# A change to a kernel

A Trainium2 kernel in raw Bass. Each change is traced through the code before it is run; then its result is given, and at the end why.

## The inputs

From the reference program:

~~~python
kernel_name = 'mk_macaron_d1_jaxref_r8_10ed35'
~~~

The reference program's inputs, by name, type and shape:

~~~text
L0_attn_x: float32 [8, 512, 128]
L0_attn_ln_w: float32 [128]
L0_attn_ln_b: float32 [128]
L0_attn_tmk: float32 [128]
L0_attn_tmv: float32 [128]
L0_attn_tmr: float32 [128]
L0_attn_decay_w: float32 [128]
L0_attn_Wk: float32 [128, 128]
L0_attn_Wv: float32 [128, 128]
L0_attn_Wr: float32 [128, 128]
L0_attn_Wo: float32 [128, 128]
L0_ffn_wf: float32 [128, 128]
L0_ffn_uf: float32 [128, 128]
L0_ffn_bf: float32 [128]
L0_ffn_wi: float32 [128, 128]
L0_ffn_ui: float32 [128, 128]
L0_ffn_bi: float32 [128]
L0_ffn_wc: float32 [128, 128]
L0_ffn_uc: float32 [128, 128]
L0_ffn_bc: float32 [128]
L0_ffn_wo: float32 [128, 128]
L0_ffn_uo: float32 [128, 128]
L0_ffn_bo: float32 [128]
L0_ffn_in_c: float32 [128]
~~~

## The kernel

This version passes the check below.

~~~python
from contextlib import ExitStack
import concourse.bass as bass
from concourse import mybir
F32 = mybir.dt.float32
F32R = mybir.dt.float32r
ALU = mybir.AluOpType
ACT = mybir.ActivationFunctionType
P = 128
T = 8
N = 512
NT = N // P
HALF = N // 2
EPS = 1e-5
WEIGHTS = ["wi", "wc", "wf", "wo", "ui", "uc", "uf", "uo", "Wk", "Wv", "Wr", "Wo"]
VECTORS = ["bi", "bc", "bf", "bo", "in_c", "decay_w", "ln_w", "ln_b", "tmk", "tmv", "tmr"]
GATES = 3
def macaron_kernel(nc, x, out, weights, vectors):
    ctx = ExitStack()
    with ctx:
        def sb(name, shape, dt=F32):
            return ctx.enter_context(nc.sbuf_tensor(name, shape, dt))
        def sem(name):
            return ctx.enter_context(nc.semaphore(name))
        X = sb("X", [P, T, NT, P])
        H = sb("H", [P, T, N])
        w_t = sb("w_t", [P, len(WEIGHTS), P])
        wx_hi, wx_lo = sb("wx_hi", [P, 4, P], F32R), sb("wx_lo", [P, 4, P], F32R)
        wc_hi, wc_lo = sb("wc_hi", [P, 4, P], F32R), sb("wc_lo", [P, 4, P], F32R)
        mix = sb("mix", [P, 6, P])
        mix_hi, mix_lo = sb("mix_hi", [P, 6, P], F32R), sb("mix_lo", [P, 6, P], F32R)
        v_cols = sb("v_cols", [P, len(VECTORS)])
        tm_cols = sb("tm_cols", [P, 6])
        decay = sb("decay", [P, 1])
        start_bias = sb("start_bias", [P, GATES])
        ident = sb("ident", [P, P])
        minus_half = sb("minus_half", [P, NT])
        bn = sb("bn", [P, 3, 2, NT, 6])
        mv = sb("mv", [P, 3, 2, NT, 2])
        sc = sb("sc", [P, 3, 2, 8, NT])
        y_rows = sb("y_rows", [P, 2, NT, P])
        x_hi, x_lo = sb("x_hi", [P, T, N], F32R), sb("x_lo", [P, T, N], F32R)
        gate = sb("gate", [P, GATES, N])
        ig, fc, c = sb("ig", [P, N]), sb("fc", [P, N]), sb("c", [P, N])
        c_hi, c_lo = sb("c_hi", [P, N], F32R), sb("c_lo", [P, N], F32R)
        x1 = sb("x1", [P, 2, NT, P])
        z_rows = sb("z_rows", [P, 2, NT, P])
        res = sb("res", [P, 2, NT, P])
        a = sb("a", [P, N])
        a_hi, a_lo = sb("a_hi", [P, 2, N + 2], F32R), sb("a_lo", [P, 2, N + 2], F32R)
        k_sb, kv, s_sb = sb("k_sb", [P, N]), sb("kv", [P, N]), sb("s_sb", [P, N])
        r_sb, ro = sb("r_sb", [P, N]), sb("ro", [P, N])
        bank = [ctx.enter_context(nc.psum_tensor(f"bank{i}", [P, N], F32)) for i in range(8)]
        ps_t0 = bank[0:2]
        ps_t = bank[0]
        ps_h = bank[1:8] + bank[5:6]
        ps_half = [bank[2:5], bank[5:8]]
        ps_k, ps_v, ps_r, ps_o = bank[1], bank[2], bank[3], bank[4]
        ps_gate = bank[5:8]
        ps_last = bank[1:5] + bank[0:1] + bank[5:8]
        S = {}
        def s(name):
            if name not in S:
                S[name] = sem(name)
            return S[name]
        V = {n: v_cols[:, i:i + 1] for i, n in enumerate(VECTORS)}
        gate_bias = [V["bi"], V["bc"], V["bf"]]
        def bias(t, g):
            return start_bias[:, g:g + 1] if isinstance(t, int) and t == 0 else gate_bias[g]
        gate_fn = [ACT.Sigmoid, ACT.Tanh, ACT.Sigmoid]
        def wait(eng, name, value):
            if isinstance(value, int) and value <= 0:
                return
            eng.wait_ge(s(name), value)
        def run_slots(eng, slot, first, loop_from, loop_to, last):
            for i in range(first, loop_from):
                slot(i, i % 2)
            if loop_to > loop_from:
                assert (loop_to - loop_from) % 2 == 0 and loop_from % 2 == 0
                if LOOPS:
                    with eng.Fori(loop_from, loop_to - 1, 2) as i:
                        slot(i, 0)
                        slot(i + 1, 1)
                else:
                    for i in range(loop_from, loop_to):
                        slot(i, i % 2)
            for i in range(loop_to, last):
                slot(i, i % 2)
        def flat(tile):
            return tile.rearrange("p n d -> p (n d)")
        block = ctx.enter_context(nc.Block())
        def load_weights(eng, group):
            eng.dma_start(w_t[:, 4 * group:4 * group + 4], weights[:, 4 * group:4 * group + 4]).then_inc(s(f"w{group}_loaded"), 16)
        @block.sync
        def _(sp):
            sp.dma_start(X[:, 0], x[0]).then_inc(s("x0_loaded"), 16)
            load_weights(sp, 0)
            sp.dma_start(X[:, 1], x[1]).then_inc(s("x1_loaded"), 16)
            for t in range(2, T):
                sp.dma_start(X[:, t], x[t]).then_inc(s(f"x{t}_loaded"), 16)
            load_weights(sp, 2)
            for t in range(T):
                sp.wait_ge(s("out_ready"), t + 1)
                sp.dma_start(out[t], X[:, t]).then_inc(s("stored"), 16)
            sp.wait_ge(s("stored"), 16 * T)
        @block.scalar
        def _(act):
            sc_e = nc.scalar
            act.dma_start(v_cols[:], vectors).then_inc(s("v_loaded"), 16)
            load_weights(act, 1)
            def normalise(dst, src, ln, par, scale_at, bias_at, done, tiles=range(NT)):
                for n in tiles:
                    i = sc_e.activation(dst[:, n], src[:, n], ACT.Identity,
                                        scale=sc[:, ln, par, scale_at, n:n + 1], bias=sc[:, ln, par, bias_at, n:n + 1])
                if n == NT - 1 or done == "y2":
                    i.then_inc(s(done), 1)
            act.wait_ge(s("v_loaded"), 16)
            sc_e.activation(decay[:], V["decay_w"], ACT.Sigmoid).then_inc(s("decay_ready"), 1)
            act.wait_ge(s("w1_loaded"), 16)
            sc_e.activation(flat(wc_hi[:]), flat(w_t[:, 4:8]), ACT.Copy).then_inc(s("wc_hi"), 1)
            def y0(t, par, tiles=range(NT)):
                if isinstance(t, int) and t >= T:
                    return
                wait(act, "sc0", t + 1)
                wait(act, "t0", t - 1)
                normalise(y_rows[:, par], X[:, t], 0, par, 1, 3, "y0", tiles)
            def hi0(t, par):
                if isinstance(t, int) and t >= T:
                    return
                wait(act, "t0", t + 1)
                sc_e.activation(x_hi[:, t], ps_t0[par][:], ACT.Copy).then_inc(s("x0_hi"), 1)
            y0(0, 0)
            hi0(0, 0)
            y0(1, 1)
            hi0(1, 1)
            act.wait_ge(s("start_bias"), 1)
            def slot0(t, par):
                for hf in range(2):
                    cols = slice(hf * HALF, (hf + 1) * HALF)
                    for g in range(GATES):
                        wait(act, f"gate1_mm{hf}", GATES * t + g + 1)
                        wait(act, f"ig1_{hf}" if g < 2 else f"fc1_{hf}", t)
                        sc_e.activation(gate[:, g, cols], ps_half[hf][g][:, :HALF], gate_fn[g],
                                        bias=bias(t, g)).then_inc(s(f"gate1_{hf}"), 1)
                    if isinstance(t, int) and t == 0:
                        if hf == 1:
                            y0(2, 0)
                            y0(3, 1)
                            hi0(2, 0)
                    else:
                        if hf == 0:
                            hi0(t + 2, par)
                        y0(t + 3, 1 - par, range(2 * hf, 2 * hf + 2))
            run_slots(act, slot0, 0, 2, T - 4, T)
            def tanh1(t):
                wait(act, "h1_mm", t + 1)
                sc_e.activation(H[:, t], ps_h[t][:], ACT.Tanh, bias=V["bo"]).then_inc(s("h1"), 1)
            def z1(t, par, tiles=range(NT)):
                wait(act, "sc1", t + 1)
                wait(act, "t1", t - 1)
                normalise(z_rows[:, par], x1[:, par], 1, par, 1, 3, "z1", tiles)
            def a1(t, par):
                wait(act, "t1", t + 1)
                wait(act, "a_lo", t)
                wait(act, "r_mm", t - 1)
                ps = ps_t if isinstance(t, int) and t == 0 else ps_r
                sc_e.activation(a[:], ps[:], ACT.Identity, scale=V["ln_w"], bias=V["ln_b"]).then_inc(s("a"), 1)
                sc_e.activation(a_hi[:, par, 2:], ps[:], ACT.Identity, scale=V["ln_w"], bias=V["ln_b"]).then_inc(s("a_hi"), 1)
            for t in range(4):
                tanh1(t)
            z1(0, 0)
            tanh1(4)
            a1(0, 0)
            tanh1(5)
            def slot1(t, par):
                tp, qpar = t - 1, 1 - par
                now = not (isinstance(t, int) and t >= T)
                nxt = not (isinstance(t, int) and t + 1 >= T)
                before = not (isinstance(t, int) and t < 1)
                if nxt and before:
                    z1(t + 1, qpar, range(NT // 2))
                if now:
                    wait(act, "k_mm", t + 1)
                    wait(act, "kv", t)
                    sc_e.activation(k_sb[:], ps_k[:], ACT.Copy).then_inc(s("k"), 1)
                if nxt:
                    z1(t + 1, qpar, range(NT // 2, NT) if before else range(NT))
                if before:
                    wait(act, "sc2", tp + 1)
                    wait(act, "t2", tp - 1)
                    normalise(y_rows[:, qpar], X[:, tp], 2, qpar, 1, 3, "y2", range(NT) if now else range(NT // 2))
                if now:
                    wait(act, "r_mm", t + 1)
                    wait(act, "ro", t)
                    sc_e.activation(r_sb[:], ps_r[:], ACT.Sigmoid).then_inc(s("r"), 1)
                if not before:
                    tanh1(6)
                if before:
                    wait(act, "t2", tp + 1)
                    sc_e.activation(x_hi[:, tp], ps_t[:], ACT.Copy).then_inc(s("x2_hi"), 1)
                if nxt:
                    a1(t + 1, qpar)
                if before:
                    for g in range(GATES):
                        wait(act, "gate2_mm", GATES * tp + g + 1)
                        wait(act, "ig2" if g < 2 else "fc2", tp)
                        sc_e.activation(gate[:, g], ps_gate[g][:], gate_fn[g],
                                        bias=bias(tp, g)).then_inc(s("gate2"), 1)
                if not before:
                    tanh1(7)
            run_slots(act, slot1, 0, 2, 6, T + 1)
            for t in range(T):
                wait(act, "h2_mm", t + 1)
                sc_e.activation(H[:, t], ps_last[t][:], ACT.Tanh, bias=V["bo"]).then_inc(s("h2"), 1)
        @block.gpsimd
        def _(pool):
            g_e = nc.gpsimd
            g_e.memset(ident[:], 0.0).then_inc(s("pool_init"), 1)
            g_e.memset(minus_half[:], -0.5).then_inc(s("pool_init"), 1)
            pool.wait_ge(s("pool_init"), 2)
            g_e.affine_select(out=ident[:], in_=ident[:], compare_op=ALU.not_equal, fill=1.0,
                              base=0, pattern=[[-1, P]], channel_multiplier=1).then_inc(s("ident_ready"), 1)
            def chain(ops, own, t, done_at):
                for n, op in enumerate(ops):
                    i = op()
                    if n + 1 in done_at:
                        i.then_inc(s(done_at[n + 1]), 1)
                        if n + 1 < len(ops):
                            wait(pool, done_at[n + 1], t + 1)
                    else:
                        i.then_inc(s(own), 1)
                        wait(pool, own, (len(ops) - len(done_at)) * t + n + 1 - sum(d <= n for d in done_at))
            def scalars(ln, t, par, own, done, used):
                mean, var = mv[:, ln, par, :, 0], mv[:, ln, par, :, 1]
                q = [sc[:, ln, par, i] for i in range(8)]
                wait(pool, used, t - 1)
                by, plus = (1.0 + EPS, EPS * EPS) if ln == 1 else (1.0, EPS)
                ops = [
                    lambda: g_e.tensor_scalar(q[0], var, by, plus, ALU.mult, ALU.add),
                    lambda: g_e.tensor_tensor(q[1], q[0], minus_half[:], ALU.pow),
                    lambda: g_e.tensor_scalar(q[2], mean, -1.0, 0.0, ALU.mult, ALU.add),
                    lambda: g_e.tensor_tensor(q[3], q[2], q[1], ALU.mult),
                ]
                if ln == 1:
                    ops += [
                        lambda: g_e.tensor_scalar(q[4], var, 1.0, EPS, ALU.mult, ALU.add),
                        lambda: g_e.tensor_tensor(q[7], q[4], minus_half[:], ALU.pow),
                        lambda: g_e.tensor_tensor(q[6], q[2], q[7], ALU.mult),
                        lambda: g_e.tensor_scalar(q[5], q[7], 1.0, 1.0, ALU.mult, ALU.add),
                    ]
                chain(ops, own, t, {4: done, 8: "sc1b"} if ln == 1 else {4: done})
            def sc0(t, par):
                if isinstance(t, int) and t >= T:
                    return
                wait(pool, "mv0", t + 1)
                scalars(0, t, par, "own0", "sc0", "y0")
            for t in range(3):
                sc0(t, t % 2)
            def mix_part(t):
                if t in (1, 2, 3):
                    j = t - 1
                    for prev in range(2):
                        i = g_e.tensor_scalar(mix[:, 2 * j + prev], w_t[:, 8 + j], tm_cols[:, 2 * j + prev:2 * j + prev + 1],
                                              0.0, ALU.mult, ALU.add)
                    if j == 2:
                        i.then_inc(s("mix_ready"), 1)
                if t == 5:
                    g_e.tensor_scalar(flat(mix_hi[:]), flat(mix[:]), 1.0, 0.0, ALU.mult, ALU.add).then_inc(s("mix_hi"), 1)
                if t == 6:
                    pool.wait_ge(s("mix_hi"), 1)
                    g_e.tensor_tensor(flat(mix_lo[:]), flat(mix[:]), flat(mix_hi[:]).bitcast(F32), ALU.subtract).then_inc(s("mix_lo"), 1)
            pool.wait_ge(s("w2_loaded"), 16)
            pool.wait_ge(s("tm_ready"), 1)
            def slot0(t, par):
                if t == 5:
                    pool.wait_ge(s("mix_ready"), 1)
                for hf in range(2):
                    cols = slice(hf * HALF, (hf + 1) * HALF)
                    wait(pool, f"gate1_{hf}", GATES * t + 2)
                    wait(pool, f"c1_{hf}", t)
                    g_e.tensor_tensor(ig[:, cols], gate[:, 0, cols], gate[:, 1, cols],
                                      ALU.mult).then_inc(s(f"ig1_{hf}"), 1)
                    if hf == 0 and t == 0:
                        sc0(3, 1)
                    if hf == (1 if t == 0 else 0):
                        sc0(t + 4, par)
                mix_part(t)
            run_slots(pool, slot0, 0, 2, 2, T)
            def res1(t, par):
                wait(pool, "sc1b", t + 1)
                wait(pool, "x2", t - 1)
                for n in range(NT):
                    i = g_e.tensor_scalar(res[:, par, n], x1[:, par, n], sc[:, 1, par, 5, n:n + 1],
                                          sc[:, 1, par, 6, n:n + 1], ALU.mult, ALU.add)
                i.then_inc(s("res1"), 1)
            def sc1(t, par):
                wait(pool, "mv1", t + 1)
                scalars(1, t, par, "own1", "sc1", "z1")
            sc1(0, 0)
            res1(0, 0)
            sc1(1, 1)
            def slot1(t, par):
                tp, qpar = t - 1, 1 - par
                nxt = not (isinstance(t, int) and t + 1 >= T)
                nxt2 = not (isinstance(t, int) and t + 2 >= T)
                before = not (isinstance(t, int) and t < 1)
                if before:
                    wait(pool, "mv2", tp + 1)
                    scalars(2, tp, qpar, "own2", "sc2", "y2")
                if isinstance(t, int) and t == T:
                    wait(pool, "sc2", T)
                    wait(pool, "t2", tp - 1)
                    for n in range(NT // 2, NT):
                        i = g_e.tensor_scalar(y_rows[:, qpar, n], X[:, tp, n], sc[:, 2, qpar, 1, n:n + 1],
                                              sc[:, 2, qpar, 3, n:n + 1], ALU.mult, ALU.add)
                    i.then_inc(s("y2_rest"), 1)
                if nxt:
                    res1(t + 1, qpar)
                if nxt2:
                    sc1(t + 2, par)
                if before and not (isinstance(t, int) and tp >= T - 2):
                    wait(pool, "gate2", GATES * tp + 2)
                    wait(pool, "c2", tp)
                    g_e.tensor_tensor(ig[:], gate[:, 0], gate[:, 1], ALU.mult).then_inc(s("ig2"), 1)
            run_slots(pool, slot1, 0, 2, 6, T + 1)
        @block.vector
        def _(dve):
            v_e = nc.vector
            def stats(src, ln, t, par, own, done, used):
                wait(dve, used, t - 1)
                for n in range(NT):
                    i = v_e.bn_stats(bn[:, ln, par, n], src[:, n])
                i.then_inc(s(own), 1)
                wait(dve, own, t + 1)
                for n in range(NT):
                    i = v_e.bn_aggr(mv[:, ln, par, n], bn[:, ln, par, n])
                i.then_inc(s(done), 1)
            def bn_part(src, ln, par, n, own):
                i = v_e.bn_stats(bn[:, ln, par, n], src[:, n])
                if n == NT - 1:
                    i.then_inc(s(own), 1)
            def aggregate_part(ln, par, n, done):
                i = v_e.bn_aggr(mv[:, ln, par, n], bn[:, ln, par, n])
                if n == NT - 1:
                    i.then_inc(s(done), 1)
            def stats0(t, par):
                if isinstance(t, int) and t >= T:
                    return
                wait(dve, f"x{t}_loaded", 16)
                stats(X[:, t], 0, t, par, "bn0", "mv0", "sc0")
            def lo0(t, par):
                if isinstance(t, int) and t >= T:
                    return
                wait(dve, "x0_hi", t + 1)
                v_e.tensor_tensor(x_lo[:, t], ps_t0[par][:], x_hi[:, t].bitcast(F32),
                                  ALU.subtract).then_inc(s("x0_lo"), 1)
            v_e.memset(ig[:], 0.0)
            v_e.memset(a_hi[:, :, 0:2].bitcast(F32), 0.0)
            v_e.memset(a_lo[:, :, 0:2].bitcast(F32), 0.0).then_inc(s("pad_ready"), 1)
            stats0(0, 0)
            stats0(1, 1)
            dve.wait_ge(s("v_loaded"), 16)
            dve.wait_ge(s("w0_loaded"), 16)
            v_e.tensor_copy(flat(wx_hi[:]), flat(w_t[:, 0:4])).then_inc(s("wx_hi"), 1)
            dve.wait_ge(s("wx_hi"), 1)
            v_e.tensor_tensor(flat(wx_lo[:]), flat(w_t[:, 0:4]), flat(wx_hi[:]).bitcast(F32), ALU.subtract).then_inc(s("wx_ready"), 1)
            dve.wait_ge(s("wc_hi"), 1)
            v_e.tensor_tensor(flat(wc_lo[:]), flat(w_t[:, 4:8]), flat(wc_hi[:]).bitcast(F32), ALU.subtract).then_inc(s("wc_ready"), 1)
            for j, name in enumerate(("tmk", "tmv", "tmr")):
                v_e.tensor_copy(tm_cols[:, 2 * j:2 * j + 1], V[name])
                i = v_e.tensor_scalar(tm_cols[:, 2 * j + 1:2 * j + 2], V[name], -1.0, 1.0, ALU.mult, ALU.add)
            i.then_inc(s("tm_ready"), 1)
            stats0(2, 0)
            dve.wait_ge(s("start_mm"), 1)
            v_e.tensor_tensor(start_bias[:], ps_t0[1][:, 0:GATES], v_cols[:, 0:GATES], ALU.add).then_inc(s("start_bias"), 1)
            lo0(0, 0)
            stats0(3, 1)
            lo0(1, 1)
            stats0(4, 0)
            def forget(t, cols):
                if isinstance(t, int) and t == 0:
                    return v_e.tensor_scalar(fc[:, cols], gate[:, 2, cols], V["in_c"], 0.0, ALU.mult, ALU.add)
                return v_e.tensor_tensor(fc[:, cols], gate[:, 2, cols], c[:, cols], ALU.mult)
            def slot0(t, par):
                ahead = not (isinstance(t, int) and t + 5 >= T)
                for hf in range(2):
                    cols = slice(hf * HALF, (hf + 1) * HALF)
                    def between(n):
                        if ahead and hf == 0:
                            bn_part(X[:, t + 5], 0, 1 - par, n, "bn0")
                        elif ahead and n < 2:
                            wait(dve, "sc0", t + 4)
                            aggregate_part(0, 1 - par, 2 * n, "mv0")
                            aggregate_part(0, 1 - par, 2 * n + 1, "mv0")
                    if ahead:
                        if hf == 0:
                            wait(dve, f"x{t + 5}_loaded", 16)
                        else:
                            wait(dve, "bn0", t + 6)
                    wait(dve, f"gate1_{hf}", GATES * (t + 1))
                    forget(t, cols).then_inc(s(f"fc1_{hf}"), 1)
                    between(0)
                    wait(dve, f"fc1_{hf}", t + 1)
                    wait(dve, f"ig1_{hf}", t + 1)
                    v_e.tensor_tensor(c[:, cols], fc[:, cols], ig[:, cols], ALU.add).then_inc(s(f"c1_{hf}"), 1)
                    between(1)
                    wait(dve, f"c1_{hf}", t + 1)
                    v_e.tensor_copy(c_hi[:, cols], c[:, cols]).then_inc(s(f"c1_hi{hf}"), 1)
                    between(2)
                    wait(dve, f"c1_hi{hf}", t + 1)
                    v_e.tensor_tensor(c_lo[:, cols], c[:, cols], c_hi[:, cols].bitcast(F32),
                                      ALU.subtract).then_inc(s(f"c1_lo{hf}"), 1)
                    between(3)
                    if hf == 0 and not (isinstance(t, int) and t == 0):
                        lo0(t + 2, par)
                if isinstance(t, int) and t == 0:
                    lo0(2, 0)
            run_slots(dve, slot0, 0, 2, 2, T)
            def front1(t, par):
                wait(dve, "th", t + 1)
                wait(dve, "res1", t - 1)
                wait(dve, "z1", t - 1)
                v_e.scalar_tensor_tensor(out=flat(x1[:, par]), in0=ps_t[:], scalar=0.5, in1=flat(X[:, t]),
                                         op0=ALU.mult, op1=ALU.add).then_inc(s("x1"), 1)
            def stats1(t, par):
                wait(dve, "x1", t + 1)
                stats(x1[:, par], 1, t, par, "bn1", "mv1", "sc1b")
            def low_a(t, par):
                wait(dve, "a_hi", t + 1)
                wait(dve, "r_mm", t - 1)
                v_e.tensor_tensor(a_lo[:, par, 2:], a[:], a_hi[:, par, 2:].bitcast(F32), ALU.subtract).then_inc(s("a_lo"), 1)
            front1(0, 0)
            stats1(0, 0)
            front1(1, 1)
            stats1(1, 1)
            low_a(0, 0)
            def c_new(t):
                wait(dve, "fc2", t + 1)
                wait(dve, "ig2", t + 1)
                v_e.tensor_tensor(c[:], fc[:], ig[:], ALU.add).then_inc(s("c2"), 1)
            def c_high(t):
                wait(dve, "c2", t + 1)
                if isinstance(t, int) and t == 0:
                    wait(dve, "h1_mm", T)
                v_e.tensor_copy(c_hi[:], c[:]).then_inc(s("c2_hi"), 1)
            def c_rest(t):
                wait(dve, "c2_hi", t + 1)
                v_e.tensor_tensor(c_lo[:], c[:], c_hi[:].bitcast(F32), ALU.subtract).then_inc(s("c2_lo"), 1)
            def slot1(t, par):
                tp, qpar = t - 1, 1 - par
                now = not (isinstance(t, int) and t >= T)
                nxt = not (isinstance(t, int) and t + 1 >= T)
                nxt2 = not (isinstance(t, int) and t + 2 >= T)
                before = not (isinstance(t, int) and t < 1)
                before2 = not (isinstance(t, int) and t < 2)
                if before2:
                    c_new(t - 2)
                    c_high(t - 2)
                    if not now:
                        c_rest(t - 2)
                if now:
                    wait(dve, "k", t + 1)
                    wait(dve, "v_mm", t + 1)
                    v_e.tensor_tensor(kv[:], ps_v[:], k_sb[:], ALU.mult).then_inc(s("kv"), 1)
                    wait(dve, "kv", t + 1)
                    wait(dve, "o_mm", t)
                    v_e.tensor_tensor_scan(s_sb[:], decay[:, 0:1].to_broadcast([P, N]), kv[:], 0.0,
                                           ALU.mult, ALU.add).then_inc(s("scan"), 1)
                    if before2:
                        c_rest(t - 2)
                if nxt2:
                    front1(t + 2, par)
                    stats1(t + 2, par)
                if now:
                    wait(dve, "o_mm", t + 1)
                    wait(dve, "r", t + 1)
                    wait(dve, "t3", t)
                    v_e.tensor_tensor(ro[:], ps_o[:], r_sb[:], ALU.mult).then_inc(s("ro"), 1)
                if before:
                    wait(dve, "x2_hi", tp + 1)
                    v_e.tensor_tensor(x_lo[:, tp], ps_t[:], x_hi[:, tp].bitcast(F32), ALU.subtract).then_inc(s("x2_lo"), 1)
                if nxt:
                    low_a(t + 1, qpar)
                if now:
                    wait(dve, "t3", t + 1)
                    wait(dve, "res1", t + 1)
                    v_e.tensor_tensor(flat(X[:, t]), ps_o[:], flat(res[:, par]), ALU.add).then_inc(s("x2"), 1)
                    wait(dve, "sc2", t - 1)
                    wait(dve, "x2", t + 1)
                    for n in range(NT):
                        bn_part(X[:, t], 2, par, n, "bn2")
                    wait(dve, "bn2", t + 1)
                    for n in range(NT):
                        aggregate_part(2, par, n, "mv2")
                if before:
                    if isinstance(t, int) and tp >= T - 2:
                        wait(dve, "gate2", GATES * tp + 2)
                        v_e.tensor_tensor(ig[:], gate[:, 0], gate[:, 1], ALU.mult).then_inc(s("ig2"), 1)
                    wait(dve, "gate2", GATES * (tp + 1))
                    forget(tp, slice(0, N)).then_inc(s("fc2"), 1)
            run_slots(dve, slot1, 0, 2, 6, T + 1)
            c_new(T - 1)
            c_high(T - 1)
            c_rest(T - 1)
            for t in range(T):
                wait(dve, "th2", t + 1)
                v_e.scalar_tensor_tensor(out=flat(X[:, t]), in0=ps_last[t][:], scalar=0.5, in1=flat(X[:, t]),
                                         op0=ALU.mult, op1=ALU.add).then_inc(s("out_ready"), 1)
        @block.tensor
        def _(pe):
            t_e = nc.tensor
            def product3(dst, w_hi, w_lo, r_hi, r_lo, start, stop):
                t_e.matmul(dst, w_hi, r_hi, start=start, stop=False)
                t_e.matmul(dst, w_lo, r_hi, start=False, stop=False)
                return t_e.matmul(dst, w_hi, r_lo, start=False, stop=stop)
            def transpose4(dst, src):
                for n in range(NT):
                    i = t_e.transpose(dst[:, n * P:(n + 1) * P], src[:, n], ident[:])
                return i
            pe.wait_ge(s("ident_ready"), 1)
            def t0(t, par):
                if isinstance(t, int) and t >= T:
                    return
                wait(pe, "y0", t + 1)
                wait(pe, "x0_lo", t - 1)
                if isinstance(t, int) and t == 1:
                    wait(pe, "start_bias", 1)
                transpose4(ps_t0[par], y_rows[:, par]).then_inc(s("t0"), 1)
            pe.wait_ge(s("pad_ready"), 1)
            for n in range(4):
                t_e.matmul(ps_half[1][2][:], ident[:], ig[:], start=True, stop=True)
            t0(0, 0)
            pe.wait_ge(s("w1_loaded"), 16)
            pe.wait_ge(s("v_loaded"), 16)
            for g in range(GATES):
                i = t_e.matmul(ps_t0[1][:, g:g + 1], w_t[:, 4 + g], V["in_c"], start=True, stop=True)
            i.then_inc(s("start_mm"), 1)
            t_e.matmul(ps_half[1][2][:], ident[:], ig[:], start=True, stop=True)
            t0(1, 1)
            pe.wait_ge(s("wx_ready"), 1)
            def slot0(t, par):
                wait(pe, "x0_lo", t + 1)
                first = isinstance(t, int) and t == 0
                for hf in range(2):
                    cols = slice(hf * HALF, (hf + 1) * HALF)
                    for g in range(GATES):
                        wait(pe, f"gate1_{hf}", GATES * (t - 1) + g + 1 if not isinstance(t, int) or t else 0)
                        i = product3(ps_half[hf][g][:, :HALF], wx_hi[:, g], wx_lo[:, g], x_hi[:, t, cols], x_lo[:, t, cols],
                                     True, first)
                        if isinstance(t, int) and t == 1 and hf == 0 and g == GATES - 1:
                            t0(2, 0)
                        if first:
                            i.then_inc(s(f"gate1_mm{hf}"), 1)
                    wait(pe, f"c1_lo{hf}", t)
                    for g in range(0 if first else GATES):
                        product3(ps_half[hf][g][:, :HALF], wc_hi[:, g], wc_lo[:, g], c_hi[:, cols], c_lo[:, cols],
                                 False, True).then_inc(s(f"gate1_mm{hf}"), 1)
                    if hf == 0 and not first:
                        t0(t + 2, par)
                if first:
                    pe.wait_ge(s("wc_ready"), 1)
            run_slots(pe, slot0, 0, 2, T - 2, T)
            def out1_x(t):
                if t == T - 1:
                    wait(pe, "h1", t - 2)
                product3(ps_h[t][:], wx_hi[:, 3], wx_lo[:, 3], x_hi[:, t], x_lo[:, t], True, False)
            def out1_c(t):
                product3(ps_h[t][:], wc_hi[:, 3], wc_lo[:, 3], c_hi[:], c_lo[:], False, True).then_inc(s("h1_mm"), 1)
            def th(t):
                wait(pe, "h1", t + 1)
                if isinstance(t, int) and t < 4:
                    wait(pe, "x1", t)
                    if t == 2:
                        wait(pe, "a_hi", 1)
                else:
                    wait(pe, "x2_lo", t - 3)
                transpose4(ps_t, H[:, t].rearrange("p (n d) -> p n d", n=NT)).then_inc(s("th"), 1)
            pe.wait_ge(s("gate1_0"), GATES * T)
            for t in range(3):
                out1_x(t)
            pe.wait_ge(s("c1_lo0"), T)
            pe.wait_ge(s("c1_lo1"), T)
            out1_c(0)
            out1_c(1)
            th(0)
            out1_c(2)
            th(1)
            pe.wait_ge(s("gate1_1"), GATES * T)
            for t in range(3, 6):
                out1_x(t)
                out1_c(t)
            def t1(t, par):
                wait(pe, "z1", t + 1)
                if isinstance(t, int) and t == 0:
                    wait(pe, "x1", 2)
                else:
                    wait(pe, "r", t)
                ps = ps_t if isinstance(t, int) and t == 0 else ps_r
                transpose4(ps, z_rows[:, par]).then_inc(s("t1"), 1)
            def mixed(dst, j, par, done):
                row, prev = slice(2, N + 2), slice(1, N + 1)
                product3(dst, mix_hi[:, 2 * j], mix_lo[:, 2 * j], a_hi[:, par, row], a_lo[:, par, row], True, False)
                product3(dst, mix_hi[:, 2 * j + 1], mix_lo[:, 2 * j + 1], a_hi[:, par, prev], a_lo[:, par, prev],
                         False, True).then_inc(s(done), 1)
            t1(0, 0)
            pe.wait_ge(s("pad_ready"), 1)
            pe.wait_ge(s("mix_lo"), 1)
            th(2)
            pe.wait_ge(s("h1"), 4)
            def attention_rows(t):
                wait(pe, "ro", t + 1)
                transpose4(ps_o, ro.rearrange("p (n d) -> p n d", n=NT)).then_inc(s("t3"), 1)
            def slot1(t, par):
                tp, qpar = t - 1, 1 - par
                now = not (isinstance(t, int) and t >= T)
                nxt = not (isinstance(t, int) and t + 1 >= T)
                nxt2 = not (isinstance(t, int) and t + 2 >= T)
                before = not (isinstance(t, int) and t < 1)
                if now:
                    wait(pe, "a_lo", t + 1)
                    wait(pe, "k", t)
                    mixed(ps_k[:], 0, par, "k_mm")
                    wait(pe, "kv", t)
                    mixed(ps_v[:], 1, par, "v_mm")
                    mixed(ps_r[:], 2, par, "r_mm")
                    if isinstance(t, int) and t == 0:
                        out1_x(6)
                    elif nxt2:
                        th(t + 2)
                    wait(pe, "scan", t + 1)
                    wait(pe, "x2", t)
                    t_e.matmul(ps_o[:], w_t[:, 11], s_sb[:], start=True, stop=True).then_inc(s("o_mm"), 1)
                if before:
                    if not now:
                        for n in range(3):
                            out2_x(n)
                    wait(pe, "y2", tp + 1)
                    if not now:
                        wait(pe, "y2_rest", 1)
                    if nxt2:
                        wait(pe, "x1", t + 3)
                    else:
                        wait(pe, "x2_lo", tp)
                    transpose4(ps_t, y_rows[:, qpar]).then_inc(s("t2"), 1)
                    if not now:
                        out2_x(3)
                if nxt:
                    t1(t + 1, qpar)
                if isinstance(t, int) and t == 0:
                    out1_c(6)
                if before:
                    wait(pe, "c2_lo", tp)
                    for g in range(0 if isinstance(t, int) and tp == 0 else GATES):
                        if isinstance(t, int) and t == T - 1 and g == 1:
                            attention_rows(t)
                        wait(pe, "gate2", GATES * (tp - 1) + g + 1 if not isinstance(t, int) or tp else 0)
                        product3(ps_gate[g][:], wc_hi[:, g], wc_lo[:, g], c_hi[:], c_lo[:], True, False)
                if now and not (isinstance(t, int) and t == T - 1):
                    attention_rows(t)
                if isinstance(t, int) and t == 0:
                    out1_x(7)
                    out1_c(7)
                if before:
                    wait(pe, "x2_lo", tp + 1)
                    for g in range(GATES):
                        product3(ps_gate[g][:], wx_hi[:, g], wx_lo[:, g], x_hi[:, tp], x_lo[:, tp],
                                 isinstance(t, int) and tp == 0, True)\
                            .then_inc(s("gate2_mm"), 1)
            def out2_x(t):
                product3(ps_last[t][:], wx_hi[:, 3], wx_lo[:, 3], x_hi[:, t], x_lo[:, t], True, False)
            run_slots(pe, slot1, 0, 2, 6, T + 1)
            out2_x(4)
            for g in range(GATES):
                wait(pe, "gate2", GATES * (T - 1) + g + 1)
                out2_x(5 + g)
            def out2_c(t, parts):
                if 0 in parts:
                    t_e.matmul(ps_last[t][:], wc_hi[:, 3], c_hi[:], start=False, stop=False)
                    t_e.matmul(ps_last[t][:], wc_lo[:, 3], c_hi[:], start=False, stop=False)
                if 1 in parts:
                    t_e.matmul(ps_last[t][:], wc_hi[:, 3], c_lo[:], start=False, stop=True).then_inc(s("h2_mm"), 1)
            pe.wait_ge(s("c2_hi"), T)
            out2_c(0, [0])
            out2_c(1, [0])
            pe.wait_ge(s("c2_lo"), T)
            out2_c(0, [1])
            out2_c(1, [1])
            for t in range(T):
                if t + 2 < T:
                    out2_c(t + 2, [0, 1])
                wait(pe, "h2", t + 1)
                transpose4(ps_last[t], H[:, t].rearrange("p (n d) -> p n d", n=NT)).then_inc(s("th2"), 1)
LOOPS = False
_WEIGHTS = {"wi": "L0_ffn_wi", "wc": "L0_ffn_wc", "wf": "L0_ffn_wf", "wo": "L0_ffn_wo",
            "ui": "L0_ffn_ui", "uc": "L0_ffn_uc", "uf": "L0_ffn_uf", "uo": "L0_ffn_uo",
            "Wk": "L0_attn_Wk", "Wv": "L0_attn_Wv", "Wr": "L0_attn_Wr", "Wo": "L0_attn_Wo"}
_VECTORS = {"bi": "L0_ffn_bi", "bc": "L0_ffn_bc", "bf": "L0_ffn_bf", "bo": "L0_ffn_bo", "in_c": "L0_ffn_in_c",
            "decay_w": "L0_attn_decay_w", "ln_w": "L0_attn_ln_w", "ln_b": "L0_attn_ln_b",
            "tmk": "L0_attn_tmk", "tmv": "L0_attn_tmv", "tmr": "L0_attn_tmr"}
def kernel(**inputs):
    import numpy as np
    import concourse.bacc as bacc
    from concourse.bass_utils import run_bass_kernel_spmd
    nc = bacc.Bacc("TRN2", target_bir_lowering=False, num_devices=1)
    arrays = {}
    def dram(name, array):
        arrays[name] = np.ascontiguousarray(array)
        return nc.dram_tensor(name, arrays[name].shape, mybir.dt.from_np(arrays[name].dtype), kind="ExternalInput").ap()
    x = dram("x", inputs["L0_attn_x"].reshape(T, NT, P, P).transpose(0, 2, 1, 3))
    weights = dram("weights", np.stack([inputs[_WEIGHTS[k]] for k in WEIGHTS]).transpose(2, 0, 1))
    vectors = dram("vectors", np.stack([inputs[_VECTORS[k]] for k in VECTORS], axis=1))
    out = nc.dram_tensor("out", (T, P, NT, P), F32, kind="ExternalOutput").ap()
    macaron_kernel(nc, x, out, weights, vectors)
    r = run_bass_kernel_spmd(nc, [arrays], core_ids=[0])
    return np.ascontiguousarray(r.results[0]["out"].transpose(0, 2, 1, 3)).reshape(T, N, P)
~~~

## The check

Each version is built for the chip and then run in the instruction-level simulator with its race detector on. The run must end, and the outputs must be finite and agree with the reference within bounds. A version can fail by a data race, a semaphore race, a deadlock, NaN or inf, wrong values, a read of memory that it has not written, or a refusal by the build. The simulator fills memory that was never written with NaN and refuses most reads of bytes that still belong to an earlier tile.

## Change 1, to the kernel above

~~~diff
--- before.py
+++ after.py
@@ -107,11 +107,11 @@
             sc_e = nc.scalar
             act.dma_start(v_cols[:], vectors).then_inc(s("v_loaded"), 16)
             load_weights(act, 1)
-            def normalise(dst, src, ln, par, scale_at, bias_at, done, tiles=range(NT)):
+            def normalise(dst, src, ln, par, scale_at, bias_at, done, tiles=range(NT), shared=False):
                 for n in tiles:
                     i = sc_e.activation(dst[:, n], src[:, n], ACT.Identity,
                                         scale=sc[:, ln, par, scale_at, n:n + 1], bias=sc[:, ln, par, bias_at, n:n + 1])
-                if n == NT - 1 or done == "y2":
+                if n == NT - 1 or shared:
                     i.then_inc(s(done), 1)
             act.wait_ge(s("v_loaded"), 16)
             sc_e.activation(decay[:], V["decay_w"], ACT.Sigmoid).then_inc(s("decay_ready"), 1)
@@ -122,16 +122,15 @@
                     return
                 wait(act, "sc0", t + 1)
                 wait(act, "t0", t - 1)
-                normalise(y_rows[:, par], X[:, t], 0, par, 1, 3, "y0", tiles)
+                normalise(y_rows[:, par], X[:, t], 0, par, 1, 3, "y0", tiles, shared=isinstance(t, int) and t == 0)
             def hi0(t, par):
                 if isinstance(t, int) and t >= T:
                     return
                 wait(act, "t0", t + 1)
                 sc_e.activation(x_hi[:, t], ps_t0[par][:], ACT.Copy).then_inc(s("x0_hi"), 1)
-            y0(0, 0)
+            y0(0, 0, range(NT // 2))
             hi0(0, 0)
             y0(1, 1)
-            hi0(1, 1)
             act.wait_ge(s("start_bias"), 1)
             def slot0(t, par):
                 for hf in range(2):
@@ -142,7 +141,9 @@
                         sc_e.activation(gate[:, g, cols], ps_half[hf][g][:, :HALF], gate_fn[g],
                                         bias=bias(t, g)).then_inc(s(f"gate1_{hf}"), 1)
                     if isinstance(t, int) and t == 0:
-                        if hf == 1:
+                        if hf == 0:
+                            hi0(1, 1)
+                        else:
                             y0(2, 0)
                             y0(3, 1)
                             hi0(2, 0)
@@ -157,17 +158,19 @@
             def z1(t, par, tiles=range(NT)):
                 wait(act, "sc1", t + 1)
                 wait(act, "t1", t - 1)
-                normalise(z_rows[:, par], x1[:, par], 1, par, 1, 3, "z1", tiles)
+                normalise(z_rows[:, par], x1[:, par], 1, par, 1, 3, "z1", tiles, shared=isinstance(t, int) and t == 0)
             def a1(t, par):
                 wait(act, "t1", t + 1)
                 wait(act, "a_lo", t)
                 wait(act, "r_mm", t - 1)
                 ps = ps_t if isinstance(t, int) and t == 0 else ps_r
                 sc_e.activation(a[:], ps[:], ACT.Identity, scale=V["ln_w"], bias=V["ln_b"]).then_inc(s("a"), 1)
+                if isinstance(t, int) and t == 0:
+                    return
                 sc_e.activation(a_hi[:, par, 2:], ps[:], ACT.Identity, scale=V["ln_w"], bias=V["ln_b"]).then_inc(s("a_hi"), 1)
             for t in range(4):
                 tanh1(t)
-            z1(0, 0)
+            z1(0, 0, range(NT // 2))
             tanh1(4)
             a1(0, 0)
             tanh1(5)
@@ -187,7 +190,8 @@
                 if before:
                     wait(act, "sc2", tp + 1)
                     wait(act, "t2", tp - 1)
-                    normalise(y_rows[:, qpar], X[:, tp], 2, qpar, 1, 3, "y2", range(NT) if now else range(NT // 2))
+                    normalise(y_rows[:, qpar], X[:, tp], 2, qpar, 1, 3, "y2", range(NT) if now else range(NT // 2),
+                              shared=not now)
                 if now:
                     wait(act, "r_mm", t + 1)
                     wait(act, "ro", t)
@@ -347,6 +351,11 @@
                     return
                 wait(dve, f"x{t}_loaded", 16)
                 stats(X[:, t], 0, t, par, "bn0", "mv0", "sc0")
+            def normalise_rest(dst, src, ln):
+                for n in range(NT // 2, NT):
+                    i = v_e.tensor_scalar(dst[:, n], src[:, n], sc[:, ln, 0, 1, n:n + 1], sc[:, ln, 0, 3, n:n + 1],
+                                          ALU.mult, ALU.add)
+                return i
             def lo0(t, par):
                 if isinstance(t, int) and t >= T:
                     return
@@ -359,20 +368,22 @@
             stats0(0, 0)
             stats0(1, 1)
             dve.wait_ge(s("v_loaded"), 16)
+            dve.wait_ge(s("sc0"), 1)
+            normalise_rest(y_rows[:, 0], X[:, 0], 0).then_inc(s("y0_rest"), 1)
             dve.wait_ge(s("w0_loaded"), 16)
             v_e.tensor_copy(flat(wx_hi[:]), flat(w_t[:, 0:4])).then_inc(s("wx_hi"), 1)
             dve.wait_ge(s("wx_hi"), 1)
             v_e.tensor_tensor(flat(wx_lo[:]), flat(w_t[:, 0:4]), flat(wx_hi[:]).bitcast(F32), ALU.subtract).then_inc(s("wx_ready"), 1)
+            lo0(0, 0)
+            dve.wait_ge(s("start_mm"), 1)
+            v_e.tensor_tensor(start_bias[:], ps_t0[1][:, 0:GATES], v_cols[:, 0:GATES], ALU.add).then_inc(s("start_bias"), 1)
+            stats0(2, 0)
             dve.wait_ge(s("wc_hi"), 1)
             v_e.tensor_tensor(flat(wc_lo[:]), flat(w_t[:, 4:8]), flat(wc_hi[:]).bitcast(F32), ALU.subtract).then_inc(s("wc_ready"), 1)
             for j, name in enumerate(("tmk", "tmv", "tmr")):
                 v_e.tensor_copy(tm_cols[:, 2 * j:2 * j + 1], V[name])
                 i = v_e.tensor_scalar(tm_cols[:, 2 * j + 1:2 * j + 2], V[name], -1.0, 1.0, ALU.mult, ALU.add)
             i.then_inc(s("tm_ready"), 1)
-            stats0(2, 0)
-            dve.wait_ge(s("start_mm"), 1)
-            v_e.tensor_tensor(start_bias[:], ps_t0[1][:, 0:GATES], v_cols[:, 0:GATES], ALU.add).then_inc(s("start_bias"), 1)
-            lo0(0, 0)
             stats0(3, 1)
             lo0(1, 1)
             stats0(4, 0)
@@ -432,6 +443,10 @@
             stats1(0, 0)
             front1(1, 1)
             stats1(1, 1)
+            dve.wait_ge(s("sc1"), 1)
+            normalise_rest(z_rows[:, 0], x1[:, 0], 1).then_inc(s("z1_rest"), 1)
+            dve.wait_ge(s("a"), 1)
+            v_e.tensor_copy(a_hi[:, 0, 2:], a[:]).then_inc(s("a_hi"), 1)
             low_a(0, 0)
             def c_new(t):
                 wait(dve, "fc2", t + 1)
@@ -465,10 +480,11 @@
                     wait(dve, "o_mm", t)
                     v_e.tensor_tensor_scan(s_sb[:], decay[:, 0:1].to_broadcast([P, N]), kv[:], 0.0,
                                            ALU.mult, ALU.add).then_inc(s("scan"), 1)
-                    if before2:
-                        c_rest(t - 2)
                 if nxt2:
                     front1(t + 2, par)
+                if now and before2:
+                    c_rest(t - 2)
+                if nxt2:
                     stats1(t + 2, par)
                 if now:
                     wait(dve, "o_mm", t + 1)
@@ -521,12 +537,14 @@
                 if isinstance(t, int) and t >= T:
                     return
                 wait(pe, "y0", t + 1)
+                if isinstance(t, int) and t == 0:
+                    wait(pe, "y0_rest", 1)
                 wait(pe, "x0_lo", t - 1)
                 if isinstance(t, int) and t == 1:
                     wait(pe, "start_bias", 1)
                 transpose4(ps_t0[par], y_rows[:, par]).then_inc(s("t0"), 1)
             pe.wait_ge(s("pad_ready"), 1)
-            for n in range(4):
+            for n in range(WARM):
                 t_e.matmul(ps_half[1][2][:], ident[:], ig[:], start=True, stop=True)
             t0(0, 0)
             pe.wait_ge(s("w1_loaded"), 16)
@@ -535,7 +553,6 @@
                 i = t_e.matmul(ps_t0[1][:, g:g + 1], w_t[:, 4 + g], V["in_c"], start=True, stop=True)
             i.then_inc(s("start_mm"), 1)
             t_e.matmul(ps_half[1][2][:], ident[:], ig[:], start=True, stop=True)
-            t0(1, 1)
             pe.wait_ge(s("wx_ready"), 1)
             def slot0(t, par):
                 wait(pe, "x0_lo", t + 1)
@@ -554,8 +571,8 @@
                     for g in range(0 if first else GATES):
                         product3(ps_half[hf][g][:, :HALF], wc_hi[:, g], wc_lo[:, g], c_hi[:, cols], c_lo[:, cols],
                                  False, True).then_inc(s(f"gate1_mm{hf}"), 1)
-                    if hf == 0 and not first:
-                        t0(t + 2, par)
+                    if hf == 0:
+                        t0(1, 1) if first else t0(t + 2, par)
                 if first:
                     pe.wait_ge(s("wc_ready"), 1)
             run_slots(pe, slot0, 0, 2, T - 2, T)
@@ -570,7 +587,7 @@
                 if isinstance(t, int) and t < 4:
                     wait(pe, "x1", t)
                     if t == 2:
-                        wait(pe, "a_hi", 1)
+                        wait(pe, "a", 1)
                 else:
                     wait(pe, "x2_lo", t - 3)
                 transpose4(ps_t, H[:, t].rearrange("p (n d) -> p n d", n=NT)).then_inc(s("th"), 1)
@@ -591,6 +608,7 @@
             def t1(t, par):
                 wait(pe, "z1", t + 1)
                 if isinstance(t, int) and t == 0:
+                    wait(pe, "z1_rest", 1)
                     wait(pe, "x1", 2)
                 else:
                     wait(pe, "r", t)
@@ -690,6 +708,7 @@
                 wait(pe, "h2", t + 1)
                 transpose4(ps_last[t], H[:, t].rearrange("p (n d) -> p n d", n=NT)).then_inc(s("th2"), 1)
 LOOPS = False
+WARM = 3
 _WEIGHTS = {"wi": "L0_ffn_wi", "wc": "L0_ffn_wc", "wf": "L0_ffn_wf", "wo": "L0_ffn_wo",
             "ui": "L0_ffn_ui", "uc": "L0_ffn_uc", "uf": "L0_ffn_uf", "uo": "L0_ffn_uo",
             "Wk": "L0_attn_Wk", "Wv": "L0_attn_Wv", "Wr": "L0_attn_Wr", "Wo": "L0_attn_Wo"}
~~~

### Trace

1. Hunks in order.
- `normalise` gains `shared`; it increments `done` on tile 3 or when shared.
- `y0(0,0)` on ACT covers tiles 0-1 of `y_rows[:,0]`; `hi0(1,1)` (reads bank1, increments `x0_hi`) moves into ACT slot0, t=0, hf=0.
- `z1(0,0)` covers tiles 0-1; `a1(0)` drops the `a_hi` activation.
- The `y2` call passes `shared=not now`.
- DVE: `normalise_rest` writes tiles 2-3 (`y0_rest`, `z1_rest`); `lo0(0,0)`, `start_bias` and `stats0(2,0)` move ahead of `wc_lo` and `tm_cols`; a new `tensor_copy` writes `a_hi[:,0,2:]`.
- DVE slot1: `c_rest(t-2)` moves after `front1(t+2)`.
- PE: `t0(0)` waits `y0_rest`; `WARM` = 3; `t0(1,1)` moves into slot0, t=0, hf=0; `th(2)` waits `a`; `t1(0)` waits `z1_rest`.

2. Counts. `y0(0,0,range(2))` ends at n=1 with shared true: `y0`=1. `y0(1..3)` each add one; the split calls for t+3 increment only at n=3. `z1(0)` adds one through shared; `z1(1)` is whole; later halves increment at n=3. `y2` for t=1..7 ends at n=3, for t=8 shared is true: 8 in all. `x0_hi` order on ACT stays 0, 1, 2, then t+2. `t0` order on PE: 0, 1 (t=0, hf=0), 2 (t=1, g=2), 3 (t=1, hf=0), onward. All counts keep their values.

3. First `normalise_rest`. It reads `sc[:,0,0,1]` and `sc[:,0,0,3]` after `dve.wait_ge(s("sc0"), 1)`; `sc0` is incremented on Pool's fourth op. `X[:,0]` was waited in `stats0(0,0)`. PE reads the tiles after `y0_rest`. `y_rows[:,0]` is next written by `y0(2,0)` after `wait(act, "t0", 1)`, which follows the transpose. ACT and DVE write disjoint tiles of SBUF.

4. Can Pool overwrite `sc[:,0,0]` while DVE still reads it? Pool `sc0(2,0)` has `wait(pool, used, 1)` on `y0`, which now covers only ACT's half. It also waits `mv0`>=3, raised by `stats0(2,0)` on DVE. Between the two on DVE stands `lo0(0,0)`, waiting `x0_hi`>=1, which needs `t0`>=1, which needs `y0_rest`>=1. That semaphore chain closes it.

5. Start-up liveness. DVE `lo0(0,0)` needs `hi0(0,0)`; ACT reaches it after `w1_loaded`, `sc0`>=1 and `t0`>=1. PE `t0(0,0)` needs `y0`, `y0_rest`, both available without anything later on DVE. PE then runs the `start_mm` matmuls and waits `wx_ready`, raised before `lo0(0,0)`. DVE writes `start_bias`; ACT passes `y0(1,1)` (`sc0`>=2, from `mv0`>=2) and its `start_bias` wait. PE slot0(0) hf=0 needs `x0_lo`>=1, runs three gates, then `t0(1,1)` with `y0`>=2 and `start_bias`>=1. ACT `hi0(1,1)` gets `t0`>=2. DVE `stats0(2,0)` waits `sc0`>=1; `stats0(3,1)` waits `sc0`>=2; `lo0(1,1)` waits `x0_hi`>=2; `stats0(4,0)` waits `sc0`>=3. Pool gives 3 after `mv0`>=3 and `y0`>=1, then waits `tm_ready`, raised before `stats0(3,1)`. ACT's t=0 gates wait on `ig1`/`fc1` with value 0, skipped. `y0(3,1)` needs `sc0`>=4: Pool runs `sc0(3,1)` after ig hf=0, needing `mv0`>=4 and `y0`>=2, both met; `t0`>=2 is met. `hi0(2,0)` needs `t0(2,0)` in PE slot 1, which needs `x0_lo`>=2 and `y0`>=3. No cycle forms.

6. Banks at start. Bank1 holds the `start_mm` columns; DVE reads them, and `t0(1,1)` overwrites only after `wait(pe, "start_bias", 1)`. ACT reads bank1 after `t0`>=2, DVE `lo0(1,1)` after `x0_hi`>=2, and `t0(3,1)` waits `x0_lo`>=2. Bank0: `t0(2,0)` waits `x0_lo`>=1. The warm-up matmuls write bank7 with `start=True`; three or four leave the same zeros. Their read of `ig` precedes `gate1_mm0`, behind which Pool's write of `ig` sits; the Trainium skill, "PSUM — Partial Sum Buffer", states that matmuls complete in program order. Hf=1 gates target banks 5-7, disjoint from bank1. `wc_ready` is still waited at the end of slot0(0).

7. Second `normalise_rest`. `x1[:,0]` was written by `front1(0,0)` and waited in `stats1(0,0)` (`x1`>=1). `sc1`>=1 comes from Pool after `mv1`>=1 with no other wait on another engine. Overwrites of `x1[:,0]` (`front1(2,0)`) and `sc[:,1,0]` (Pool `sc1(2,0)`, after `mv1`>=3) come after DVE's `wait_ge(s("a"), 1)`, and `a` needs `t1`>=1, which needs `z1_rest`. `z1(2,0)` rewrites `z_rows[:,0]` after `t1`>=1. `t1(0,0)` needs `x1`>=2, raised before the new block, so it is live.

8. The `a_hi` copy. The source `a` is written by ACT under semaphore `a`, waited at 1. The destination is F32R written by `tensor_copy` from fp32, the operand form of `c_hi` and `wx_hi`; start offset 8 bytes, element-aligned. Columns 0:2 come from the memset and are disjoint. `low_a(0,0)` waits `a_hi`>=1, ordering the same-engine read. PE `mixed` waits `a_lo`>=1. `a` is rewritten by `a1(1)` after `a_lo`>=1. The hi plus lo split still sums to `a`.

9. Semaphore `a_hi` now has two incrementing engines. Can ACT's increment meet the wait for 1? `a1(1,1)` waits `a_lo`>=1, raised by `low_a(0,0)` after its wait on `a_hi`>=1. The second increment therefore follows the first and its wait. Values 2..8 come from ACT in order, for `low_a(1..7)`.

10. Bank0 around `th(2)`. `a1(0)` now reads `ps_t` once; `th(2)` waits `a`>=1, attached to that activation, and `x1`>=2. At that point `a` can be only 1: `a1(1)` needs `t1`>=2, later on PE. The removed activation carried no wait.

11. Moving `c_rest(t-2)`. It waits `c2_hi`>=t-1. Does `front1(t+2)` depend on `c2_lo`? At t=2: `front1(4,0)` waits `th`>=5; PE slot1(2) issues `th(4)` after `x2_lo`>=1 (DVE slot 1), before its `wait(pe, "c2_lo", 1)`. `res1`>=3 comes from Pool slot1(1), `z1`>=3 from ACT slot1(1). Then `c_rest(0)` raises `c2_lo`=1. At t=5, `th(7)` and `c_rest(3)` follow the same pattern. At t=6, 7 nothing stands between; t=8 takes the `not now` path. The count stays one per slot.

12. The write of `c_lo` against PE reads. `c_high(t-2)` follows `fc2`>=t-1, behind `gate2` and `gate2_mm` of step t-2, whose matmuls read the older `c_lo`; at t=2 `h1_mm`>=8 covers the first phase. A later write keeps these. `c` is rewritten by `c_new(t-1)` in the next slot after `fc2`>=t, which needs gates whose matmuls waited `c2_lo`>=t-1. Neighbours: `front1` has one PSUM and one SBUF input, `c_rest` two SBUF inputs from partition 0. `stats1` still waits `x1`>=t+3.

13. No fault is found: counts agree, no wait cycle forms, every new read has a writer and a wait. The riskiest new access is the DVE write of `a_hi[:,0,2:]` with a second incrementer on `a_hi`, closed by `wait(act, "a_lo", t)` in `a1`; next is the Pool rewrite of `sc[:,0,0]`, closed through `lo0(0,0)` and `wait(pe, "y0_rest", 1)`. The forecast is a pass.

Verdict before the run: it passes the check (chance of passing: 85 in 100).

### Result

The version passed the check.

## Why change 1 passed

A near version failed with a data race:

~~~text
PsumBankConflict: PSUM bank conflict (core 0): Activation READ(bank0) and the earlier DVE READ(bank0) both use PSUM bank 0, partitions 0-31, and nothing orders them: the earlier instruction is DVE instruction #172 and engine Activation is only synchronized with DVE instructions through #171.
[cut]
~~~

From that version to this one:

~~~diff
--- before.py
+++ after.py
@@ -446,7 +446,6 @@
             dve.wait_ge(s("sc1"), 1)
             normalise_rest(z_rows[:, 0], x1[:, 0], 1).then_inc(s("z1_rest"), 1)
-            dve.wait_ge(s("t1"), 1)
-            v_e.tensor_scalar(a_hi[:, 0, 2:], ps_t[:], V["ln_w"], V["ln_b"], ALU.mult, ALU.add).then_inc(s("a_hi"), 1)
             dve.wait_ge(s("a"), 1)
+            v_e.tensor_copy(a_hi[:, 0, 2:], a[:]).then_inc(s("a_hi"), 1)
             low_a(0, 0)
             def c_new(t):
@@ -589,5 +588,4 @@
                     wait(pe, "x1", t)
                     if t == 2:
-                        wait(pe, "a_hi", 1)
                         wait(pe, "a", 1)
                 else:
~~~

The fragile place is bank 0 (`ps_t`) just after `t1(0, 0)` transposes `z_rows[:, 0]` into it. The change moves the first `a_hi` write from ACT to DVE, so a second engine needs that data.

In the near version DVE took it from PSUM: `tensor_scalar(a_hi[:, 0, 2:], ps_t[:], ...)` behind `dve.wait_ge(s("t1"), 1)`. ACT's `a1(0, 0)` reads `ps_t` behind `wait(act, "t1", t + 1)`, the same value 1. Both reads start from one increment and neither waits on the other.

The message names engines and bank, not lines. DVE #172 is likely that `tensor_scalar`, and #171 likely the last op of `normalise_rest`, which ACT knows through `z1_rest` and `t1`.

The rule is in the message and in the Trainium skill, "PSUM — Partial Sum Buffer": two engines on one bank and quadrant at once collide, reads against reads included, with an error status and mostly wrong data for the readers.

The passing version has `v_e.tensor_copy(a_hi[:, 0, 2:], a[:])` after `dve.wait_ge(s("a"), 1)`. Its source is SBUF, and `a` is incremented by ACT's one read of `ps_t`. DVE's earlier read, `front1(1, 1)`, is closed by `wait(pe, "x1", 2)` in `t1`. Before the change both reads of `ps` in `a1` ran on ACT. A chip run: not run.

The trace in hindsight. The forecast was right. Step 8 decided it, by finding the copy's source `a` written by ACT and waited at 1; step 10 added that `a1(0)` reads `ps_t` once. The trace never asked whether DVE and ACT could meet on bank 0, and its last step credited `wait(act, "a_lo", t)`, which orders the two incrementers of `a_hi` but not the bank. Step 8 rested the legality of the F32R destination on its likeness to `c_hi` and `wx_hi`; the accepted build settles that for the builder. The run also settles, for the simulator, the liveness argued in steps 5 and 11.

To carry over. When a consumer of a PSUM tile moves from ScalarE to VectorE, list every engine that reads that bank and check that they are ordered against each other: two reads released by the same matmul semaphore still collide on a bank and quadrant.
